# A change to a kernel

A Trainium2 kernel in raw Bass. Each change is traced through the code before it is run; then its result is given, and at the end why.

## The inputs

The reference program's inputs, by name, type and shape:

~~~text
x: float32 [3125, 256]
src: int32 [50000]
dst: int32 [50000]
edge_attr_2: float32 [50000, 2]
edge_type_2: int32 [50000]
L0_gnn_W_forward: float32 [64, 256]
L0_gnn_W_reverse: float32 [64, 256]
L0_gnn_attn_forward: float32 [1, 4, 64]
L0_mix_Wq: float32 [256, 256]
L0_mix_Wkv: float32 [512, 256]
L0_mix_Wproj: float32 [256, 256]
L0_mix_bproj: float32 [256]
L0_ffn_router_w1: float32 [256, 128]
L0_ffn_router_b1: float32 [128]
L0_ffn_router_w2: float32 [128, 6]
L0_ffn_router_b2: float32 [6]
L0_ffn_expert_w1: float32 [6, 256, 256]
L0_ffn_expert_b1: float32 [6, 256]
L0_ffn_expert_w2: float32 [6, 256, 256]
L0_ffn_expert_b2: float32 [6, 256]
L0_ffn_expert_w3: float32 [6, 256, 256]
L0_ffn_expert_b3: float32 [6, 256]
L1_gnn_Wq: float32 [256, 256]
L1_gnn_bq: float32 [256]
L1_gnn_Wk: float32 [256, 256]
L1_gnn_bk: float32 [256]
L1_gnn_Wv: float32 [256, 256]
L1_gnn_bv: float32 [256]
L1_gnn_Wo: float32 [256, 256]
L1_gnn_bo: float32 [256]
L1_mix_W_qkv: float32 [256, 384]
L1_mix_W_out: float32 [128, 256]
L1_mix_b_out: float32 [256]
L1_ffn_attention_mask: float32 [8, 1, 1, 128]
L1_ffn_wr: float32 [256, 1]
L1_ffn_br: float32 [1]
L1_ffn_w1: float32 [256, 1024]
L1_ffn_b1: float32 [1024]
L1_ffn_w2: float32 [1024, 256]
L1_ffn_b2: float32 [256]
L2_gnn_W_rel: float32 [2, 256, 256]
L2_gnn_b_rel: float32 [2, 256]
L2_gnn_W_ih: float32 [1024, 256]
L2_gnn_b_ih: float32 [1024]
L2_gnn_b_hh: float32 [1024]
L2_gnn_W1: float32 [128, 256]
L2_gnn_b1: float32 [128]
L2_gnn_W2: float32 [128, 128]
L2_gnn_b2: float32 [128]
L2_gnn_W3: float32 [256, 128]
L2_gnn_b3: float32 [256]
L2_mix_Wqkv: float32 [256, 768]
L2_mix_Wout: float32 [256, 256]
L2_mix_gamma: float32 [256]
L2_ffn_router_w: float32 [8, 256]
L2_ffn_w1: float32 [8, 256, 256]
L2_ffn_b1: float32 [8, 256]
L2_ffn_w2: float32 [8, 256, 256]
L2_ffn_b2: float32 [8, 256]
L3_gnn_W1: float32 [256, 256]
L3_gnn_a_src1: float32 [4, 64]
L3_gnn_a_dst1: float32 [4, 64]
L3_gnn_b1: float32 [256]
L3_gnn_W2: float32 [256, 256]
L3_gnn_a_src2: float32 [1, 256]
L3_gnn_a_dst2: float32 [1, 256]
L3_gnn_b2: float32 [256]
L3_mix_Wq: float32 [256, 256]
L3_mix_Wk: float32 [256, 256]
L3_mix_Wv: float32 [256, 256]
L3_mix_Wm: float32 [256, 256]
L3_mix_W1: float32 [512, 512]
L3_mix_W2: float32 [512, 256]
L3_mix_g1: float32 [256]
L3_mix_b1: float32 [256]
L3_mix_g2: float32 [256]
L3_mix_b2: float32 [256]
L3_ffn_gate_w: float32 [256, 8]
L3_ffn_gate_b: float32 [8]
L3_ffn_w1: float32 [8, 256, 1024]
L3_ffn_b1: float32 [8, 1024]
L3_ffn_w2: float32 [8, 1024, 256]
L3_ffn_b2: float32 [8, 256]
~~~

## The kernel

This version passes the check below. Parts that the changes do not touch are left out, as marked.

~~~python
from contextlib import ExitStack, contextmanager
import numpy as np
import concourse.bass as bass
from concourse import mybir
F32 = mybir.dt.float32
BF16 = mybir.dt.bfloat16
I32 = mybir.dt.int32
U32 = mybir.dt.uint32
ALU = mybir.AluOpType
ACT = mybir.ActivationFunctionType
X = mybir.AxisListType.X
DVE_ONLY = [mybir.EngineType.DVE]
PE_ONLY = [mybir.EngineType.PE]
ds = bass.ds
P = 128
# ... lines 16 to 28 left out
SB = 8
ST = -(-(E // P + NT) // (2 * SB)) * 2 * SB
# ... lines 31 to 36 left out
        self.eng, self.sem, self.base, self.k = eng, sem, 0, 0
    def __call__(self, ins, meanwhile=None):
# ... lines 39 to 57 left out
class Stage:
    def __init__(self, kit, name):
        self.kit, self.nc, self.name = kit, kit.nc, name
# ... lines 61 to 63 left out
    def sb(self, name, shape, dt=F32):
        return self.ctx.enter_context(self.nc.sbuf_tensor(f"{self.name}_{name}", shape, dt))
    def ps(self, name, shape, dt=F32):
        return self.ctx.enter_context(self.nc.psum_tensor(f"{self.name}_{name}", shape, dt))
    def sem(self, name):
        s = self.nc.alloc_semaphore(f"{self.name}_{name}")
        self.sems.append(s)
        return s
# ... lines 72 to 76 left out
def bcast(ap, n, at):
    shape = list(ap.shape)
    shape.insert(at, n)
    return ap.unsqueeze(at).to_broadcast(shape)
def rank_edges(kit, name, orders, room):
# ... lines 82 to 84 left out
    with Stage(kit, name) as s:
# ... lines 86 to 103 left out
        after = s.sb("after", [P, NT])
# ... lines 105 to 121 left out
        loaded, blanked, blank_set, dve_chain = (s.sem(n) for n in ("loaded", "blanked", "blank_set", "dve_chain"))
        scattered = [s.sem(f"scattered{b}") for b in range(4)]
        cast, hot, histogram, totals, prefix, based, begins = ({} for _ in range(7))
# ... lines 125 to 292 left out
            def _(pool):
                pool.wait_ge(recorded[0], 6)
                pool.wait_ge(blanked, 2 * 16 * (ST // 32))
                scatter_slots(pool, orders[0], scattered, placed[0])
# ... lines 297 to 309 left out
NB = ST // SB
SEQ = 2 * SB + 1
def prepare(kit, name, slots, to, heads, directed):
    nc = kit.nc
    chunks = [(c, min(P, ST - c)) for c in range(0, ST, P)]
    with Stage(kit, name) as s:
# ... lines 316 to 318 left out
        lo = s.sb("lo", [P, ST])
# ... lines 320 to 327 left out
        through = s.sb("through", [1, ST])
# ... lines 329 to 333 left out
        loaded, keyed, copied, rowed, turned, walled, stored, chain = (
            s.sem(n) for n in ("loaded", "keyed", "copied", "rowed", "turned", "walled", "stored", "chain"))
# ... lines 336 to 402 left out
def sum_pass(kit, name, order, row_table, acc):
    nc = kit.nc
    F = row_table.shape[1]
    RING = 4
    TURNS = NB // RING
    buckets = order["buckets"]
    with Stage(kit, name) as s:
# ... lines 410 to 418 stand in the diff
            def _(sp):
                sp.dma_start(index[:], order["rel"]).then_inc(loaded, 16)
                sp.dma_start(lo[:], order["lo"]).then_inc(loaded, 16)
                sp.wait_ge(loaded, 32)
            @block.gpsimd
            def _(pool):
                pool.wait_ge(loaded, 32)
                for n in range(NB):
                    if n >= RING:
                        pool.wait_ge(summed, (n - RING + 1) * SB)
                    for k in range(SB):
                        t = n * SB + k
                        pool.indirect_dma_start(
                            rows[:, n % RING, k, :], None, row_table,
                            bass.IndirectOffsetOnAxis(index[:, t:t + 1].bitcast(U32), 0)).then_inc(gathered[n % RING], 16)
            @block.tensor
            def _(pe):
                with pe.Fori(0, TURNS) as i:
                    for u in range(RING):
                        n = i * RING + u
                        pe.wait_ge(hotted, n + 1)
# ... lines 440 to 458 stand in the diff
                        for k in range(SB):
                            dve.wait_ge(summed, n * SB + (k + 1))
# ... lines 461 to 467 stand in the diff
    W = V + 1
    F = H * W
    M = F + H
    R = SB * H
    KW = D if kind == "dot" else 0
    keyed = kind != "dual"
    RW = row_table.shape[1]
    RWS = RW if kind == "dual" else KW + M
    LAG = 1 if kind == "dot" else 2
    RING = LAG + 2
    UNROLL = 6 if RING == 3 else 4
# ... lines 479 to 485 stand in the diff
    act_heads = {"dual": 3, "dot": 0, "add": 2 if H > 1 else 1}[kind]
    buckets = order["buckets"]
# ... lines 488 to 490 left out
    KEYS = RING * H
    with Stage(kit, name) as s:
        index = s.sb("index", [P, ST], I32)
        lo = s.sb("lo", [P, ST])
        last = s.sb("last", [P, ST])
        rows = s.sb("rows", [P, RING, SB, RWS])
        hot = s.sb("hot", [P, RING, SB, P])
# ... lines 498 to 518 left out
        if keyed:
            lo_rows = s.sb("lo_rows", [P, 2, SB * P], BF16)
            hot_t = s.sb("hot_t", [P, 2, SB * P], F32 if kind == "dot" else BF16)
            lined = [s.sem(f"lined{b}") for b in range(2)]
        if kind == "dot":
            ps_key = s.ps("ps_key", [P, 2, 512])
            asked = s.sb("asked", [P, SB, KW])
            spread = s.sem("spread")
        if kind == "add":
            key_sum = s.sb("key_sum", [P, R])
# ... lines 529 to 545 stand in the diff
            return rhs[:, c % RING] if kind == "dual" else rows[:, c % RING, :, KW:KW + M]
        def parts(c):
            return values(c)[:, :, 0:F].rearrange("p k (h w) -> p k h w", h=H)
# ... lines 549 to 559 left out
        with nc.Block() as block:
            @block.sync
            def _(sp):
                n = 3
                sp.dma_start(index[:], order["other"]).then_inc(loaded, 16)
                sp.dma_start(lo[:], order["lo"]).then_inc(loaded, 16)
# ... lines 566 to 583 left out
            def _(pool):
                pool.wait_ge(loaded, 64 if kind == "dual" else 48)
                for n in range(NB):
                    if n >= RING and kind == "dual":
                        pool.wait_ge(used, n - RING + 1)
                    for k in range(SB):
                        t = n * SB + k
                        if n >= RING and kind != "dual":
                            pool.wait_ge(summed, (n - RING) * SB + k + 1)
                        pool.indirect_dma_start(
                            rows[:, n % RING, k, 0:RW], None, row_table,
                            bass.IndirectOffsetOnAxis(index[:, t:t + 1].bitcast(U32), 0)).then_inc(gathered[n % RING], 16)
            @block.vector
# ... lines 597 to 605 stand in the diff
                        dve.wait_ge(expanded, (n - 1) * (SB // 2 if kind == "dot" else 2))
                    v.tensor_scalar(hot_t[:, c % 2, :], lo_rows[:, c % 2, :], kit.node[:, 0:1], None,
                                    ALU.is_equal).then_inc(columns_hot, 1)
                def score_rows(n, c, ring_turn):
                    g = rows[:, c % RING]
                    out = by_head(score)
                    dve.wait_ge(gathered[c % RING], ring_turn * (16 * SB) + 16 * SB)
                    if kind == "dot":
# ... lines 614 to 616 left out
                        if c >= 1:
                            dve.wait_ge(lowered, n)
                        v.tensor_reduce(out, g[:, :, 0:KW].rearrange("p k (h v) -> p k h v", h=H), X,
# ... lines 620 to 625 stand in the diff
                        link(v.tensor_reduce(key_sum[:].rearrange("p (k h) -> p k h", h=H), parts3, X, ALU.add))
                        link(v.tensor_tensor(out, g[:, :, F:M], key_sum[:].rearrange("p (k h) -> p k h", h=H), ALU.add))
                        v.scalar_tensor_tensor(out=score, in0=score, scalar=0.2, in1=score, op0=ALU.mult,
                                               op1=ALU.max).then_inc(scored, 1)
                    if kind == "dual":
                        if c >= 2:
                            dve.wait_ge(weighed_act, n - 1)
# ... lines 633 to 680 left out
                def weigh(n, c):
# ... lines 682 to 685 left out
                    scale = bcast(parts(c)[:, :, act_heads:H, V], V, 3)
# ... lines 687 to 695 left out
                def merge(n, c, r, tiles):
                    for k in tiles:
                        dve.wait_ge(summed, n * SB + (k + 1))
                        if k == 0:
                            dve.wait_ge(rescaled, n + 1)
                        else:
                            dve.wait_ge(merged, n * SB + (k + BANKS))
                        a = acc[:, ds(r[k], 1), :].squeeze(1)
                        v.tensor_tensor(a, ps_sum[:, (c * SB + k) % BANKS, 0:M], a, ALU.add).then_inc(merged, 1)
                def step(n, c, ring_turn, wall_turn):
                    new, old = c < NB, c >= LAG
                    m, d = n - LAG, c - LAG
                    if new:
                        score_rows(n, c, ring_turn)
                    if old:
                        r = nc.values_load_multi_w_load_instructions(
                            buckets[:, ds(m * SB, SB)], engines=DVE_ONLY, min_val=0, max_val=NT - 1,
                            skip_runtime_bounds_check_because="a count of 1 to NT buckets begun, less one")[1]
                        rescale(m, d, r)
# ... lines 715 to 722 stand in the diff
                        weigh(n - 1, c - 1)
                    if new:
                        chain_maxima(n, c)
                    if old:
                        merge(m, d, r, (1, 2))
                    if new:
# ... lines 729 to 737 left out
                    if old:
                        merge(m, d, r, (6, 7) if LAG == 1 and new else (5, 6, 7))
# ... lines 740 to 742 left out
                link(v.memset(chain_wall[:, :, H * SEQ:H * SEQ + 1], -BIG))
                link(v.memset(minus[:], -1.0))
# ... lines 745 to 751 stand in the diff
                links = 5 + {"dual": 2, "add": 2, "dot": 0}[kind]
                steps(lambda count: link.loop(count, UNROLL * links), step)
            @block.tensor
            def _(pe):
# ... lines 756 to 759 left out
                def expand_keys(n, c, r, j):
                    pe.wait_ge(columns_hot, n + 1)
                    if c:
                        pe.wait_ge(scored, n)
                    for k in range(4 * j, 4 * j + 4):
                        ins = nc.tensor.matmul(ps_c[:, KEYS + k * PARTS:KEYS + (k + 1) * PARTS], hot_t[:, c % 2, k * P:(k + 1) * P],
                                               key_rows[:, ds(r[k], 1), :].squeeze(1), start=True, stop=True)
                    ins.then_inc(expanded, 1)
                def expand_pair(n, c, r, j):
                    pe.wait_ge(columns_hot, n + 1)
                    if c or j >= 2:
                        pe.wait_ge(spread, n * (SB // 2) + (j - 1))
                    for k in (2 * j, 2 * j + 1):
                        ins = nc.tensor.matmul(ps_key[:, j % 2, (k % 2) * D:(k % 2 + 1) * D], hot_t[:, c % 2, k * P:(k + 1) * P],
                                               key_rows[:, ds(r[k], 1), :].squeeze(1), start=True, stop=True)
                    ins.then_inc(expanded, 1)
# ... lines 776 to 778 left out
                def stay_busy(count):
                    for _ in range(count):
                        nc.tensor.matmul(ps_idle[:], idle[:, 0:P], idle[:, 0:512], start=True, stop=True)
# ... lines 782 to 799 left out
                def spread_factor(n, c):
                    at_ = (c % RING) * H
                    to = ps_c[:, at_:at_ + H]
                    pe.wait_ge(fell, n + 1)
# ... lines 804 to 814 stand in the diff
                                pe.wait_ge(weighed_act, n + 1)
                            if act_heads < H:
                                pe.wait_ge(weighed_dve, n + 1)
                        pe.wait_ge(merged, n * SB + (k + 1))
                        nc.tensor.matmul(ps_sum[:, (c * SB + k) % BANKS, 0:M], hot[:, c % RING, k, :], values(c)[:, k, :],
                                         start=True, stop=True).then_inc(summed, 1)
                def step(n, c, ring_turn, wall_turn):
                    new, old, more = c < NB, c >= LAG, keyed and c + 1 < NB
                    m, d = n - LAG, c - LAG
                    later = kind == "dot" and c + 2 < NB
                    if more and kind == "dot":
                        r = 4 * [None] + list(key_registers(n + 1, 4, 4))
                    elif more:
                        r = key_registers(n + 1)
# ... lines 829 to 879 stand in the diff
                            expand_pair(n + 2, c + 2, r, j)
                if keyed:
                    r = key_registers(0)
                    for j in range(4 if kind == "dot" else 2):
                        if kind == "dot":
                            expand_pair(0, 0, r, j)
                        else:
                            expand_keys(0, 0, r, j)
                if kind == "dot":
                    r = key_registers(1, 0, 4)
                    for j in (0, 1):
                        expand_pair(1, 1, r, j)
# ... lines 892 to 897 stand in the diff
                        act.wait_ge(used, n)
                    nc.scalar.copy(asked[:, 2 * j:2 * j + 2, :].rearrange("p k w -> p (k w)"),
                                   ps_key[:, j % 2, :]).then_inc(spread, 1)
                def fall_factor(n, c):
                    act.wait_ge(chained, n * 3 + 3)
                    if c:
                        act.wait_ge(factored, n)
                    nc.scalar.activation(factor[:], fall[:], ACT.Exp).then_inc(raised, 1)
                    act.wait_ge(raised, n + 1)
                    nc.scalar.activation(factor[:], factor[:], ACT.Identity, bias=minus[:]).then_inc(fell, 1)
                def weights(n, c):
                    act.wait_ge(lowered, n + 1)
                    if kind == "dual" and c >= RING:
                        act.wait_ge(summed, (n - (RING - 1)) * SB)
                    nc.scalar.activation(parts(c)[:, :, :, V], by_head(shifted[:]), ACT.Exp).then_inc(weighted, 1)
                def weigh(n, c):
# ... lines 914 to 916 left out
                    for k in range(SB):
                        for h in range(act_heads):
                            out = parts(c)[:, k, h, 0:V]
                            src = msg[:, c % 2, k, 0:V] if kind == "dual" else out
                            ins = nc.scalar.activation(out, src, ACT.Copy, scale=parts(c)[:, k, h, V:V + 1])
# ... lines 922 to 939 stand in the diff
                steps(lambda count: act.Fori(0, count), step)
def at(buf, f, c):
# ... lines 942 to 945 left out
def layernorm(kit, name, src, dst, gamma=None, beta=None, add_to=None):
# ... lines 947 to 956 left out
        averaged, centred, squared, spread, rooted, inverted, sent, normed, chain = (
            s.sem(n) for n in ("averaged", "centred", "squared", "spread", "rooted", "inverted", "sent", "normed", "chain"))
# ... lines 959 to 989 left out
            def _(act):
                for c in range(NC):
                    act.wait_ge(centred, c + 1)
                    if c >= 2:
                        act.wait_ge(spread, c - 1)
                    nc.scalar.activation(square[:, c % 2], chunk(dst, c), ACT.Square).then_inc(squared, 1)
                act.wait_ge(spread, NC)
                nc.scalar.activation(root[:], ps_var[0:NC, 0:CW], ACT.Sqrt, bias=kit.eps[0:NC, :]).then_inc(rooted, 1)
# ... lines 998 to 1022 left out
    def __init__(self, w, src, dst, bias=None, func="linear", add=False, blocks=None, scale=1.0,
                 floor=0.0, plus=0.0, other=None):
        self.floor, self.plus, self.other = floor, plus, other
        self.w, self.src, self.dst, self.bias, self.func, self.add = w, src, dst, bias, func, add
        self.ins = sum(x.shape[1] for x in (src if isinstance(src, tuple) else (src,)))
        self.outs = blocks or w.shape[2] // P
        self.scale = scale
# ... lines 1030 to 1032 left out
def layers(kit, name, stack, loads=(), last=None):
# ... lines 1034 to 1038 left out
    with Stage(kit, name) as s:
# ... lines 1040 to 1042 left out
        loaded, made_act, taken_act, made_dve, taken_dve, lowered, raised, chain = (
            s.sem(n) for n in ("loaded", "made_act", "taken_act", "made_dve", "taken_dve", "lowered", "raised", "chain"))
        with nc.Block() as block:
            @block.sync
            def _(sp):
                for to, frm in loads:
                    sp.dma_start(to, frm).then_inc(loaded, 16)
                if loads:
                    sp.wait_ge(loaded, 16 * len(loads))
# ... lines 1052 to 1077 left out
            def _(act):
# ... lines 1079 to 1083 left out
                with act.Fori(0, NC) as c:
                    a = d = e = 0
                    for y in stack:
                        for o in range(y.outs):
                            if not y.dve:
                                act.wait_ge(made_act, c * acts + (a + 1))
                                nc.scalar.activation(y.dst[:, o, :], ps_act[:, a % 4, 0:CW], y.func,
                                                     bias=y.bias[:, o:o + 1] if y.bias is not None else 0.0,
                                                     scale=y.scale).then_inc(taken_act, 1)
                                a += 1
                            else:
                                d += 1
                                if y.func == "elu1":
# ... lines 1097 to 1101 left out
                                    nc.scalar.activation(power[:, e % 2, :], ps_dve[:, (d - 1) % 4, 0:CW], ACT.Relu,
                                                         scale=-1.0).then_inc(lowered, 1)
                                    act.wait_ge(lowered, c * elus + (e + 1))
                                    nc.scalar.activation(power[:, e % 2, :], power[:, e % 2, :], ACT.Exp,
                                                         scale=-1.0).then_inc(raised, 1)
# ... lines 1107 to 1147 left out
def turn_rows(kit, name, rows, dst, add=False, bias=None):
    nc = kit.nc
    W = min(P, rows.shape[2])
# ... lines 1151 to 1202 left out
def rows_of(kit, name, groups, finish, loads=(), sink=None, links=0, setup=None):
# ... lines 1204 to 1210 left out
        ps = [s.ps(f"ps{j}", [P, 2, 512]) for j in range(len(groups))]
        loaded, staged, made, taken, chain, set_up = (
            s.sem(n) for n in ("loaded", "staged", "made", "taken", "chain", "set_up"))
# ... lines 1214 to 1288 left out
def context(kit, name, ksrc, wk, vsrc, wv, halves, out, elu, den=None, col_scale=None, scale=1.0):
# ... lines 1290 to 1293 left out
    with Stage(kit, name) as s:
# ... lines 1295 to 1303 left out
        staged, made, lowered, raised, taken, summed, set_up, chain, ready = (
# ... lines 1305 to 1401 left out
def soft_keys(kit, name, kt, total):
    nc = kit.nc
    halves = kt.shape[1]
    with Stage(kit, name) as s:
        top = s.sb("top", [P, halves])
        neg = s.sb("neg", [P, halves])
        maxed, raised, chain = s.sem("maxed"), s.sem("raised"), s.sem("chain")
        with nc.Block() as block:
            @block.vector
            def _(dve):
                link = Chain(dve, chain)
                link(nc.vector.tensor_reduce(top[:], kt[:, :, 0:N], X, ALU.max))
                nc.vector.tensor_scalar(neg[:], top[:], -1.0, None, ALU.mult).then_inc(maxed, 1)
            @block.scalar
            def _(act):
                act.wait_ge(maxed, 1)
                for h in range(halves):
                    nc.scalar.activation(kt[:, h, 0:N], kt[:, h, 0:N], ACT.Exp, bias=neg[:, h:h + 1],
                                         accum_out=total[:, h:h + 1]).then_inc(raised, 1)
def top_two(kit, name, logits, experts, comb, probs_weight):
    nc = kit.nc
    E_ = experts
    with Stage(kit, name) as s:
# ... lines 1425 to 1431 left out
        ready, raised, chain = s.sem("ready"), s.sem("raised"), s.sem("chain")
        with nc.Block() as block:
            @block.scalar
            def _(act):
                act.wait_ge(ready, 1)
                nc.scalar.activation(p[:], p[:], ACT.Exp).then_inc(raised, 1)
                if not probs_weight:
                    act.wait_ge(ready, 2)
                    nc.scalar.activation(t[:], t[:], ACT.Exp).then_inc(raised, 1)
# ... lines 1441 to 1476 left out
def experts(kit, name, xnt, x, weights, biases, last_bias, comb_t, func, to_scatter=None):
# ... lines 1478 to 1484 left out
    with Stage(kit, name) as s:
# ... lines 1486 to 1493 left out
        with nc.Block() as block:
            @block.gpsimd
            def _(pool):
                if to_scatter:
                    scatter_slots(pool, to_scatter, scattered)
# ... lines 1499 to 1541 left out
            def _(act):
                act.sem_inc(taken, 4)
                with act.Fori(0, NC) as c:
                    for e in range(EX):
                        for l in range(hid):
                            for o in range(HB):
# ... lines 1548 to 1551 left out
                                nc.scalar.activation(hidden[l][:, e % B, o, :], ps_h[:, a % 4, 0:CW], func,
                                                     bias=biases[l][:, e, o:o + 1]).then_inc(taken, 1)
# ... lines 1554 to 1570 left out
        rows = s.sb("rows", [64, 2, D])
        a = s.sb("a", [64, 4])
        ps = s.ps("ps", [P, 4, 4])
        loaded, made, placed = s.sem("loaded"), s.sem("made"), s.sem("placed")
        with nc.Block() as block:
            @block.sync
            def _(sp):
                sp.dma_start(rows[:], w_rows).then_inc(loaded, 16)
                sp.dma_start(a[:], attn_t).then_inc(loaded, 16)
                sp.dma_start(w_pair[:, :, 0:64], kit.dram["L0_w_fwd"]).then_inc(loaded, 16)
                sp.dma_start(w_pair[:, :, 68:132], kit.dram["L0_w_rev"]).then_inc(loaded, 16)
                sp.wait_ge(loaded, 64)
            @block.tensor
            def _(pe):
                pe.wait_ge(loaded, 64)
                for d in range(2):
                    for f in range(2):
                        ins = nc.tensor.matmul(ps[:, 2 * d + f, :], rows[:, d, f * P:(f + 1) * P], a[:], start=True,
                                               stop=True)
                ins.then_inc(made, 1)
            @block.vector
            def _(dve):
                dve.wait_ge(made, 1)
                for d in range(2):
                    nc.vector.tensor_copy(w_pair[:, :, 68 * d + 64:68 * d + 68], ps[:, 2 * d:2 * d + 2, :])
def finish_directed(kit, name, acc, out):
    nc = kit.nc
    H, V = 4, 65
    with Stage(kit, name) as s:
# ... lines 1600 to 1608 left out
        maxed, turned, spread, fallen, raised, chain, all_max = (
# ... lines 1610 to 1633 left out
            def _(pe):
                pe.wait_ge(maxed, 1)
                nc.tensor.transpose(ps_t[0:H, 0:P], top[:], kit.ident[:]).then_inc(turned, 1)
                pe.wait_ge(all_max, 1)
                nc.tensor.matmul(ps_b[:, 0:H], kit.ones[0:H, :], diag[:], start=True, stop=True).then_inc(spread, 1)
            @block.scalar
            def _(act):
                act.wait_ge(fallen, 1)
                nc.scalar.activation(f[:], f[:], ACT.Exp).then_inc(raised, 1)
def finish_softmax(kit, name, acc, heads, width, out, own_score=None, own_dram=None):
    nc = kit.nc
    H, V = heads, width
    with Stage(kit, name) as s:
        z = s.sb("z", [P, NT, H])
        if own_dram is not None:
            own = s.sb("own", [P, NT, H * V])
            new = s.sb("new", [P, NT, H])
            mx = s.sb("mx", [P, NT, H])
            fall = s.sb("fall", [P, 2, NT, H])
        loaded, fallen, raised, chain = (s.sem(n) for n in ("loaded", "fallen", "raised", "chain"))
        with nc.Block() as block:
            @block.sync
            def _(sp):
                if own_dram is not None:
                    sp.dma_start(own[:], own_dram[0:NP, 0:H * V].rearrange("(t p) w -> p t w", p=P)
                                 ).then_inc(loaded, 16)
                    sp.wait_ge(loaded, 16)
            @block.scalar
            def _(act):
                if own_dram is not None:
                    act.wait_ge(fallen, 1)
                    nc.scalar.activation(fall[:], fall[:], ACT.Exp).then_inc(raised, 1)
# ... lines 1666 to 1701 left out
        loaded, cleared, compared, counted, own, chain = (
            s.sem(n) for n in ("loaded", "cleared", "compared", "counted", "own", "chain"))
        with nc.Block() as block:
            @block.sync
            def _(sp):
                sp.dma_start(real[:], kit.dram["node_real"]).then_inc(loaded, 16)
                sp.wait_ge(loaded, 16)
            @block.gpsimd
            def _(pool):
                nc.gpsimd.memset(comb_t, 0.0).then_inc(cleared, 1)
            @block.tensor
            def _(pe):
                for t in range(NT):
                    pe.wait_ge(compared, upto[t])
                    for j, (c, w) in enumerate(banks):
                        ins = nc.tensor.matmul(ps_rank[0:1, j, 0:w], ones_b[:], beaten[:, t % 3, c:c + w],
                                               start=t == 0, stop=t == NT - 1)
                    ins.then_inc(counted, 1)
# ... lines 1720 to 1755 left out
def gates(kit, name, agg, w, bias, hn):
    nc = kit.nc
    with Stage(kit, name) as s:
# ... lines 1759 to 1761 left out
        ps = s.ps("ps", [P, 6, 512])
# ... lines 1763 to 1765 left out
        with nc.Block() as block:
            @block.tensor
            def _(pe):
                with pe.Fori(0, NC) as c:
                    for o in range(6):
                        pe.wait_ge(taken, c * 6 + (o + 1))
                        for f in range(2):
                            ins = nc.tensor.matmul(ps[:, o, 0:CW], w[:, f, o * P:(o + 1) * P],
                                                   agg[:, f, ds(c * CW, CW)], start=f == 0, stop=f == 1)
                        ins.then_inc(made, 1)
            @block.scalar
            def _(act):
                act.sem_inc(taken, 6)
                act.wait_ge(celled, 1)
                with act.Fori(0, NC) as c:
                    for o in range(6):
# ... lines 1782 to 1784 left out
                        nc.scalar.activation(gate[:, o, :], ps[:, o, 0:CW], ACT.Tanh if o in (2, 3) else ACT.Sigmoid,
                                             bias=b[:, o:o + 1]).then_inc(taken, 1)
# ... lines 1787 to 1804 left out
        lowered, raised, divided, chain = (s.sem(n) for n in ("lowered", "raised", "divided", "chain"))
# ... lines 1806 to 1832 left out
            def _(act):
                def one(t, u):
                    act.wait_ge(lowered, t + 1)
                    nc.scalar.activation(e[:, u, :], shifted[:, u, :], ACT.Exp).then_inc(raised, 1)
                with act.Fori(0, PAIRS) as i:
                    one(i * 2, 0)
                    one(i * 2 + 1, 1)
                one(NT - 1, 0)
# ... lines 1841 to 1862 left out
        loaded, ready, raised, chosen, counted, chain = (
            s.sem(n) for n in ("loaded", "ready", "raised", "chosen", "counted", "chain"))
        with nc.Block() as block:
            @block.sync
            def _(sp):
                sp.dma_start(spare[:], kit.dram["node_spare"]).then_inc(loaded, 16)
                sp.dma_start(real[:], kit.dram["node_real"]).then_inc(loaded, 16)
                sp.wait_ge(loaded, 32)
            @block.scalar
            def _(act):
                act.wait_ge(ready, 1)
                nc.scalar.activation(p[:], p[:], ACT.Exp).then_inc(raised, 1)
            @block.tensor
            def _(pe):
                pe.wait_ge(chosen, 1)
                flat = one[:].rearrange("p t e -> p (t e)")
                nc.tensor.matmul(ps_in[:, 0:NT * E_], kit.later[:], flat, start=True, stop=True)
                nc.tensor.matmul(ps_all[:, 0:NT * E_], kit.ones[:], flat, start=True, stop=True).then_inc(counted, 1)
# ... lines 1881 to 1918 left out
def move_rows(kit, name, rows, table, place, scatter, blank=None):
# ... lines 1920 to 1926 left out
            def _(dve):
                nc.vector.memset(zero[:], 0.0).then_inc(cleared, 1)
            @block.sync
            def _(sp):
                sp.wait_ge(cleared, 1)
                if scatter:
                    n = table.shape[0] * D // (P * 2048)
                    for j in range(n):
                        sp.dma_start(table[j * 1024:(j + 1) * 1024, :].rearrange("(p a) d -> p (a d)", p=P),
                                     zero[:]).then_inc(cleaned, 16)
                    sp.wait_ge(cleaned, 16 * n)
# ... lines 1938 to 1960 left out
        rows = s.sb("rows", [P, 2, CAPT, D])
# ... lines 1962 to 1964 left out
        loaded = [s.sem(f"loaded{b}") for b in range(2)]
        stored = [s.sem(f"stored{b}") for b in range(2)]
        turned, copied, made, taken, summed, written = (
            s.sem(n) for n in ("turned", "copied", "made", "taken", "summed", "written"))
# ... lines 1969 to 2053 left out
            def _(dve):
                nc.vector.tensor_tensor(rows, rows, bcast(scale, rows.shape[2], 2), ALU.mult)
def constants(kit, ctx):
    nc = kit.nc
    kit.ident = ctx.enter_context(nc.sbuf_tensor("ident", [P, P], F32))
    kit.iota = ctx.enter_context(nc.sbuf_tensor("iota", [P, P], F32))
    kit.earlier = ctx.enter_context(nc.sbuf_tensor("earlier", [P, P], F32))
    kit.later = ctx.enter_context(nc.sbuf_tensor("later", [P, P], F32))
    kit.tile_no = ctx.enter_context(nc.sbuf_tensor("tile_no", [P, ST], F32))
    kit.ones = ctx.enter_context(nc.sbuf_tensor("ones", [P, P], F32))
    kit.mean = ctx.enter_context(nc.sbuf_tensor("mean", [P, P], F32))
    kit.mean_to = ctx.enter_context(nc.sbuf_tensor("mean_to", [P, NC, NC], F32))
    kit.node = ctx.enter_context(nc.sbuf_tensor("node", [P, 1], F32))
    kit.eps = ctx.enter_context(nc.sbuf_tensor("eps", [P, 1], F32))
    kit.heads = ctx.enter_context(nc.sbuf_tensor("heads", [P, P], F32))
    kit.pick = ctx.enter_context(nc.sbuf_tensor("pick", [P, 8, P], F32))
    with Stage(kit, "constants") as s:
        loaded, filled, cleared = s.sem("loaded"), s.sem("filled"), s.sem("cleared")
        with nc.Block() as block:
            @block.sync
            def _(sp):
                for name, to in (("ident", kit.ident), ("iota", kit.iota), ("earlier", kit.earlier),
                                 ("later", kit.later), ("tile_no", kit.tile_no), ("heads", kit.heads), ("pick", kit.pick), ("node", kit.node)):
                    sp.dma_start(to[:], kit.dram[name]).then_inc(loaded, 16)
                sp.wait_ge(loaded, 16 * 8)
            @block.vector
            def _(dve):
                nc.vector.memset(kit.ones[:], 1.0).then_inc(filled, 1)
                nc.vector.memset(kit.mean[:], 1.0 / D).then_inc(filled, 1)
                nc.vector.memset(kit.eps[:], 1e-5).then_inc(filled, 1)
                nc.vector.memset(kit.mean_to[:], 0.0).then_inc(cleared, 1)
                dve.wait_ge(cleared, 1)
                nc.vector.memset(kit.mean_to[:].rearrange("p a b -> p (a b)")[:, 0:NC * NC:NC + 1], 1.0 / D
                                 ).then_inc(filled, 1)
# ... lines 2088 to 2090 left out
        loaded = s.sem("loaded")
        with nc.Block() as block:
            @block.sync
            def _(sp):
                for to, frm in pairs:
                    sp.dma_start(to, frm).then_inc(loaded, 16)
                sp.wait_ge(loaded, 16 * len(pairs))
# ... lines 2098 to 2102 left out
            def _(dve):
                nc.vector.memset(buf, 0.0)
def add_in(kit, name, x, other, bias=None):
# ... lines 2106 to 2109 left out
            def _(dve):
                for f in range(2):
                    nc.vector.scalar_tensor_tensor(out=x[:, f, :], in0=other[:, f, :],
                                                   scalar=bias[:, f:f + 1] if bias is not None else 0.0,
                                                   in1=x[:, f, :], op0=ALU.add, op1=ALU.add)
# ... lines 2115 to 2119 left out
            def _(dve):
                for f in range(2):
                    nc.vector.tensor_scalar(x[:, f, :], x[:, f, :], gamma[:, f:f + 1], beta[:, f:f + 1], ALU.mult,
                                            ALU.add)
# ... lines 2124 to 2127 left out
        low, raised, chain = s.sem("low"), s.sem("raised"), s.sem("chain")
# ... lines 2129 to 2140 left out
            def _(act):
                for f in range(2):
                    act.wait_ge(low, f + 1)
                    nc.scalar.activation(e[:, f, :], e[:, f, :], ACT.Exp).then_inc(raised, 1)
class Memory:
    def __init__(self, kit):
        self.kit, self.ctx = kit, ExitStack()
    def __enter__(self):
        return self
    def __call__(self, name, shape, dt=F32):
        return self.ctx.enter_context(self.kit.nc.sbuf_tensor(name, shape, dt))[:]
# ... lines 2152 to 2168 left out
        def sink(sp, t, u, extra, sem=None):
# ... lines 2170 to 2177 left out
        rows = m("L0_rows", [P, NT, D])
# ... lines 2179 to 2226 left out
        def sink(sp, t, u, extra, sem=None):
# ... lines 2228 to 2234 left out
        rows = m("L1_rows", [P, NT, D])
# ... lines 2236 to 2314 left out
def attend(kit, name, j, heads, src, order, table, rows):
    nc = kit.nc
    V = D // heads + 1
    F = heads * V
# ... lines 2319 to 2352 left out
        chain = s.sem("chain")
        with nc.Block() as block:
            @block.vector
            def _(dve):
                link = Chain(dve, chain)
                v = nc.vector
                link(v.tensor_copy(parts[0], value))
                link(v.tensor_tensor(left[:], value, parts[0], ALU.subtract))
                link(v.tensor_copy(parts[1], left[:]))
                link(v.tensor_tensor(left[:], left[:], parts[1], ALU.subtract))
                link(v.tensor_copy(parts[2], left[:]))
# ... lines 2364 to 2366 left out
        chain = s.sem("chain")
        with nc.Block() as block:
            @block.vector
            def _(dve):
                link = Chain(dve, chain)
                link(nc.vector.tensor_tensor(out, a, b, ALU.add))
                nc.vector.scalar_tensor_tensor(out=out, in0=out, scalar=0.2, in1=out, op0=ALU.mult, op1=ALU.max)
# ... lines 2374 to 2377 left out
        rows, gb1, gb2 = m("L3_rows", [P, NT, D]), *m.loaded("L3_gb1", "L3_gb2")
# ... lines 2379 to 2401 left out
        back, scale = m("L3_back", [P, NT], U32), m("L3_scale", [P, NT])
# ... lines 2403 to 2413 left out
        rows = m("L3_taken", [P, NT, D])
# ... lines 2415 to 2428 left out
    kit = Kit(nc, dram)
# ... lines 2430 to 2485 left out
    o["iota"] = np.tile(r.astype(np.float32), (P, 1))
# ... lines 2487 to 2587 left out
~~~

## The check

Each version is built for the chip and then run in the instruction-level simulator with its race detector on. The run must end, and the outputs must be finite and agree with the reference within bounds. A version can fail by a data race, a semaphore race, a deadlock, NaN or inf, wrong values, a read of memory that it has not written, or a refusal by the build. The simulator fills memory that was never written with NaN and refuses most reads of bytes that still belong to an earlier tile.

## Change 1, to the kernel above

~~~diff
--- before.py
+++ after.py
@@ -410,9 +410,9 @@
         index = s.sb("index", [P, ST], I32)
         lo = s.sb("lo", [P, ST])
         rows = s.sb("rows", [P, RING, SB, F])
-        hot = s.sb("hot", [P, 2, SB, P])
+        hot = s.sb("hot", [P, RING, SB, P])
         ps_sum = s.ps("ps_sum", [P, 4, 512])
-        loaded, hotted, summed, merged = (s.sem(n) for n in ("loaded", "hotted", "summed", "merged"))
+        loaded, apart, hotted, summed, merged = (s.sem(n) for n in ("loaded", "apart", "hotted", "summed", "merged"))
         gathered = [s.sem(f"gathered{b}") for b in range(RING)]
         with nc.Block() as block:
             @block.sync
@@ -440,19 +440,32 @@
                         pe.wait_ge(gathered[u], i * (16 * SB) + 16 * SB)
                         for k in range(SB):
                             pe.wait_ge(merged, n * SB + (k + 1))
-                            nc.tensor.matmul(ps_sum[:, k % 4, 0:F], hot[:, u % 2, k, :], rows[:, u, k, :],
+                            nc.tensor.matmul(ps_sum[:, k % 4, 0:F], hot[:, u, k, :], rows[:, u, k, :],
                                              start=True, stop=True).then_inc(summed, 1)
-            @block.vector
-            def _(dve):
+            @block.scalar
+            def _(act):
+                act.wait_ge(loaded, 32)
                 def hots(n, u):
-                    nc.vector.tensor_tensor(hot[:, u % 2], bcast(kit.iota[:], SB, 1),
-                                            bcast(lo[:, ds(n * SB, SB)], P, 2), ALU.is_equal).then_inc(hotted, 1)
+                    for k in range(SB):
+                        ins = nc.scalar.activation(hot[:, u, k, :], kit.iota[:], ACT.Abs, scale=-1.0,
+                                                   bias=lo[:, ds(n * SB + k, 1)])
+                    ins.then_inc(apart, 1)
+                    act.wait_ge(apart, n + 1)
+                    nc.scalar.activation(hot[:, u], hot[:, u], ACT.Relu, scale=-1.0,
+                                         bias=kit.ones[:, 0:1]).then_inc(hotted, 1)
+                for u in range(RING):
+                    hots(u, u)
+                with act.Fori(0, TURNS - 1) as i:
+                    for u in range(RING):
+                        act.wait_ge(summed, i * (RING * SB) + (u + 1) * SB)
+                        hots(i * RING + RING + u, u)
+            @block.vector
+            def _(dve):
                 nc.vector.memset(acc[:], 0.0).then_inc(merged, 4)
                 dve.wait_ge(loaded, 32)
                 with dve.Fori(0, TURNS) as i:
                     for u in range(RING):
                         n = i * RING + u
-                        hots(n, u)
                         r = nc.values_load_multi_w_load_instructions(
                             buckets[:, ds(n * SB, SB)], engines=DVE_ONLY, min_val=0, max_val=NT - 1,
                             skip_runtime_bounds_check_because="a count of 1 to NT buckets begun, less one")[1]
@@ -461,7 +474,7 @@
                             dve.wait_ge(merged, n * SB + (k + 4))
                             a = acc[:, ds(r[k], 1), :].squeeze(1)
                             nc.vector.tensor_tensor(a, ps_sum[:, k % 4, 0:F], a, ALU.add).then_inc(merged, 1)
-FILLS = {'dual': 2, 'dot': 2, 'add': 1}
+IDLE = {"dual": (4, 3, 3, 2), "dot": (0, 2, 3, 1), "add": (1, 3, 3, 2)}
 def edge_pass(kit, name, kind, order, row_table, key_rows, heads, width, acc):
     nc = kit.nc
     H, V = heads, width
@@ -479,7 +492,7 @@
     BEGIN = 4
     BANKS = 3 if kind == "dot" else 4
     AHEAD = 2 if kind == "dot" else 1
-    FILL = FILLS[kind]
+    AT_SCORE, AT_ROWS, AT_CHAIN, AT_BACK = IDLE[kind]
     PARTS = 3 * H
     HALF = RW // 2
     assert (NB - BEGIN) % UNROLL == 0 and UNROLL * SB % BANKS == 0
@@ -529,17 +542,16 @@
         ps_sum = s.ps("ps_sum", [P, BANKS, 512])
         ps_a = s.ps("ps_a", [P, 512])
         ps_c = s.ps("ps_c", [P, 512])
-        if FILL:
-            ps_idle = s.ps("ps_idle", [P, 512])
-            idle = kit.pick[:].rearrange("p e n -> p (e n)").bitcast(BF16)
+        ps_idle = s.ps("ps_idle", [P, 512])
+        idle = kit.pick[:].rearrange("p e n -> p (e n)").bitcast(BF16)
         loaded, hotted, columns_hot, expanded, used = (
             s.sem(n) for n in ("loaded", "hotted", "columns_hot", "expanded", "used"))
         scored, turned, maxed, rowed, chained, fell, factored = (
             s.sem(n) for n in ("scored", "turned", "maxed", "rowed", "chained", "fell", "factored"))
         columned, widened, returned, lowered, listed, weighted = (
             s.sem(n) for n in ("columned", "widened", "returned", "lowered", "listed", "weighted"))
-        weighed_act, weighed_dve, summed, merged, rescaled, raised, chain = (
-            s.sem(n) for n in ("weighed_act", "weighed_dve", "summed", "merged", "rescaled", "raised", "chain"))
+        weighed_act, weighed_dve, summed, merged, rescaled, raised, apart, chain = (
+            s.sem(n) for n in ("weighed_act", "weighed_dve", "summed", "merged", "rescaled", "raised", "apart", "chain"))
         gathered = [s.sem(f"gathered{b}") for b in range(RING)]
         walled = [s.sem(f"walled{b}") for b in range(2)]
         def values(c):
@@ -597,9 +609,6 @@
             def _(dve):
                 link = Chain(dve, chain)
                 v = nc.vector
-                def hots(n, c):
-                    v.tensor_tensor(hot[:, c % RING], bcast(kit.iota[:], SB, 1), bcast(lo[:, ds(n * SB, SB)], P, 2),
-                                    ALU.is_equal).then_inc(hotted, 1)
                 def hot_columns(n, c, turn):
                     dve.wait_ge(lined[c % 2], turn * 16 + 16)
                     if c >= 2:
@@ -620,6 +629,8 @@
                                         ALU.add).then_inc(scored, 1)
                     if kind == "add":
                         dve.wait_ge(expanded, n * 2 + 2)
+                        if c >= 1:
+                            dve.wait_ge(factored, n)
                         if c >= 1:
                             dve.wait_ge(lowered, n)
                         parts3 = ps_c[:, KEYS:KEYS + 3 * R].rearrange("p (k h three) -> p k h three", h=H, three=3)
@@ -715,8 +726,6 @@
                         merge(m, d, r, (0,))
                     if new:
                         tile_maxima(n, c, wall_turn)
-                    if c + 1 < NB:
-                        hots(n + 1, c + 1)
                     if keyed and c + AHEAD < NB:
                         hot_columns(n + AHEAD, c + AHEAD, wall_turn + (AHEAD + c % 2) // 2)
                     if LAG == 2 and 1 <= c <= NB:
@@ -745,7 +754,6 @@
                 v.memset(acc[:], 0.0).then_inc(merged, BANKS)
                 dve.wait_ge(loaded, 64 if kind == "dual" else 48)
                 dve.wait_ge(merged, BANKS)
-                hots(0, 0)
                 if keyed:
                     for c in range(AHEAD):
                         hot_columns(c, c, 0)
@@ -804,11 +812,13 @@
                     if c >= LAG:
                         pe.wait_ge(rescaled, n - (LAG - 1))
                     begin = hot[0:1, c % RING, 0, :]
+                    pe.wait_ge(hotted, n + 1)
                     nc.tensor.matmul(to, kit.ones[0:1, :], kit.ones[0:1, 0:H], start=True, stop=False)
                     nc.tensor.matmul(to, begin, factor[:], start=False, stop=True).then_inc(factored, 1)
                 def sums(n, c, tiles):
                     for k in tiles:
                         if k == 0:
+                            pe.wait_ge(hotted, n + 1)
                             pe.wait_ge(listed, n + 1)
                             pe.wait_ge(weighted, n + 1)
                             if act_heads:
@@ -829,51 +839,29 @@
                     def add(*tiles):
                         if old:
                             sums(m, d, tiles)
-                    def expand(*halves_):
-                        for j in halves_:
-                            if more and kind == "add":
-                                expand_keys(n + 1, c + 1, r, j)
-                    stay_busy(FILL)
+                    add(*range(BANKS))
+                    if kind == "dot" and more:
+                        expand_pair(n + 1, c + 1, r, 2)
+                        expand_pair(n + 1, c + 1, r, 3)
+                    stay_busy(AT_SCORE)
                     if new:
                         turn_scores(n, c)
-                    stay_busy(FILL)
-                    add(0, 1)
-                    if kind == "dual":
-                        add(2, 3)
-                    stay_busy(FILL)
+                    stay_busy(AT_ROWS)
                     if new:
                         row_maxima(n, c)
-                    if kind != "dual":
-                        add(2)
-                    else:
-                        add(4)
-                    stay_busy(FILL)
+                    add(BANKS)
+                    stay_busy(AT_CHAIN)
+                    if more and kind == "add":
+                        expand_keys(n + 1, c + 1, r, 0)
+                        expand_keys(n + 1, c + 1, r, 1)
                     if new:
                         column_maxima(n, c)
-                    stay_busy(FILL)
-                    if kind == "dot" and more:
-                        expand_pair(n + 1, c + 1, r, 2)
-                    if kind == "add":
-                        add(3, 4)
-                    if kind == "dual":
-                        add(5, 6)
-                        stay_busy(FILL)
-                    expand(0)
+                    add(BANKS + 1, BANKS + 2)
+                    stay_busy(AT_BACK)
                     if new:
                         turn_back(n, c)
-                    if kind == "dot":
-                        add(3, 4)
-                    if kind != "dual":
-                        add(5)
-                    if new:
                         spread_factor(n, c)
-                    expand(1)
-                    if kind == "dot" and more:
-                        expand_pair(n + 1, c + 1, r, 3)
-                    if kind == "dual":
-                        add(7)
-                    else:
-                        add(6, 7)
+                    add(*range(BANKS + 3, SB))
                     if later:
                         r = key_registers(n + 2, 0, 4)
                         for j in (0, 1):
@@ -892,6 +880,17 @@
                 steps(lambda count: pe.Fori(0, count), step)
             @block.scalar
             def _(act):
+                def hots(n, c):
+                    if c >= RING:
+                        act.wait_ge(summed, (n - RING + 1) * SB)
+                        act.wait_ge(factored, n - RING + 1)
+                    for k in range(SB):
+                        ins = nc.scalar.activation(hot[:, c % RING, k, :], kit.iota[:], ACT.Abs, scale=-1.0,
+                                                   bias=lo[:, ds(n * SB + k, 1)])
+                    ins.then_inc(apart, 1)
+                    act.wait_ge(apart, n + 1)
+                    nc.scalar.activation(hot[:, c % RING], hot[:, c % RING], ACT.Relu, scale=-1.0,
+                                         bias=kit.ones[:, 0:1]).then_inc(hotted, 1)
                 def copy_asked(n, c, j):
                     act.wait_ge(expanded, n * (SB // 2) + (j + 1))
                     if c:
@@ -922,18 +921,16 @@
                     ins.then_inc(weighed_act, 1)
                 def step(n, c, ring_turn, wall_turn):
                     if kind == "dot" and c + 1 < NB:
-                        for j in (0, 1):
+                        for j in range(4):
                             copy_asked(n + 1, c + 1, j)
                     if c < NB:
                         fall_factor(n, c)
-                    if kind == "dot" and c + 1 < NB:
-                        copy_asked(n + 1, c + 1, 2)
-                    if c < NB:
                         weights(n, c)
                         weigh(n, c)
-                    if kind == "dot":
-                        if c + 1 < NB:
-                            copy_asked(n + 1, c + 1, 3)
+                    if c + 1 < NB:
+                        hots(n + 1, c + 1)
+                act.wait_ge(loaded, 64 if kind == "dual" else 48)
+                hots(0, 0)
                 if kind == "dot":
                     for j in range(4):
                         copy_asked(0, 0, j)
~~~

### Trace

1. Hunks in order.
 - sum_pass: `hot` goes from 2 to RING=4 slots; semaphore `apart` is new; `hots` moves from `nc.vector` to `nc.scalar`; the PE reads `hot[:, u]`.
 - edge_pass setup: IDLE counts replace FILLS; `ps_idle` and `idle` become unconditional; `apart` is new.
 - edge_pass DVE: `hots` is removed; for "add", `score_rows` gains `wait_ge(factored, n)`.
 - edge_pass PE: `wait_ge(hotted, n + 1)` in `spread_factor` and `sums`; the step is reordered.
 - edge_pass ACT: `hots` is added with waits on `summed` and `factored`; `copy_asked` is regrouped.

2. Arithmetic. `Abs` with scale -1 and bias lo gives |lo - iota|; `Relu` with scale -1 and bias 1 gives 1 where equal and 0 for any other integer. The Trainium skill's ScalarE page gives func(scale*in+bias), with [128,1] pointer operands, so `lo[:, ds(..., 1)]` and `kit.ones[:, 0:1]` are legal. Abs and relu are named there as filler in every table set, so Exp is not lost. Output is SBUF fp32, 128 or 1024 elements. Closed.

3. sum_pass hand run. Are slots reused too early? The prologue fills batches 0 to 3. At i=0, u=0 the wait is `summed >= 8` (batch 0 done), then batch 4 goes into slot 0. At i=1, u=2 the wait is 32+24=56, batches 0 to 6 done, and batch 10 goes into slot 2, last used by 6. The last trip, i=TURNS-2, u=3, writes batch NB-1. `apart` is n+1 after the eighth Abs, and ScalarE is strict FIFO, so the Relu sees all eight. The PE waits `hotted, n + 1`. `lo` is covered by ACT's wait of `loaded` 32. Growth is 8 KiB per partition; the total cannot be formed. Closed.

4. edge_pass slot reuse. `hots(n+1)` closes ACT step n. With RING=4, batch 4 waits `summed` (4-3)*8=8 and `factored` 1: batch 0's matmuls and its `begin` read are finished. With RING=3 (dot), batch 3 waits 8 and 1, batch 10 waits 64 and 8, covering batch 7 in the same slot. Batch 0 waits only `loaded`, 64 or 48, matching n=3 DMAs and the dual total. Both printed PE readers wait `hotted`, in `spread_factor` and at k == 0. Closed by those lines.

5. Can ACT's new wait deadlock? ACT step n needs batch n+1-RING summed. For LAG=2, RING=4 that is batch n-3, summed in PE step n-1. For dot it is n-2, also PE step n-1. That step needs `fell` n, raised in ACT step n-1, before the current wait. No cycle.

6. Summing first in the PE step. `add(*range(BANKS))` now precedes `turn_scores(n)`. For k<BANKS the `merged` wait is m*8+k+1, met by the initial BANKS plus merges of earlier batches: with m=5, k=3, it is 44, and 4+40 is available. `weighed_dve` for LAG=2 needs m=n-2, and `weigh(n - 1, c - 1)` runs in DVE step n, so m was weighed in step n-1. For dot, m=n-1, and the merge list's special case for LAG 1 suggests weighing in step n-1, but that line and the increment of `listed` are left out; nothing printed makes either depend on `turn_scores(n)`.

7. Later sums. `add(BANKS)` needs m*8+BANKS+1, so merge 0, which DVE runs before `tile_maxima`. `add(BANKS+1, BANKS+2)` needs merges 1 and 2, which DVE runs right after `chain_maxima`, itself before the PE's `column_maxima` result is needed. The last group needs merge 3 for add/dual, and 3 and 4 for dot. Does any merge now wait on a later sum? For dot, 3, 4 and 5 moved ahead of `turn_back`; for add, 3 moved to the front, 4 to after `row_maxima`, 5 and 6 ahead of `turn_back`; for dual only 0 to 3 moved forward. No sum moved later, so no merge waits longer in program order.

8. dot pairs. `expand_pair(n+1, .., 2)` waits `columns_hot` n+2, given by `hot_columns` two ahead in DVE step n-1, and `spread` (n+1)*4+1, which is `copy_asked(n+1, 0)`, now first in ACT step n. That copy waits `used` n+1, from `score_rows(n)` at the top of DVE step n (its increment is left out). Pair 3 needs one more copy, also at the front. All four copies now precede `fall_factor(n)`; they need pairs 2 and 3, which now precede `turn_scores(n)`, so no loop passes through `chained`. The order of `expanded` stays 0,1,2,3 per batch. `ps_key` bank j%2 is rewritten only after the copy two before it. The register list `r` is replaced only at the end.

9. add and bank `ps_c`. `expand_keys(n+1)`, both halves, now precedes `spread_factor(n)`. Can DVE read keys while the factor matmuls write the same bank? Formerly the second half followed the factor matmuls. Now `score_rows(n+1)` waits `expanded`, which no longer implies them, but the new `dve.wait_ge(factored, n)` does: at batch 5 it requires factor batches 0 to 4. The PSUM page of the Trainium skill makes a same-bank access an error, so this line is essential.

10. The opposite direction: could the earlier `expand_keys(n+1)` write while `rescale(m)` reads `ps_c`? The PE has just passed `add(BANKS)`, whose `merged` wait implies merge 0 of m, and that merge waits `rescaled, n + 1` for its own batch. With no old batch there is no rescale. The key reads of `score_rows(n)` precede `scored` n+1, awaited by `expand_keys`. Its `columns_hot` n+2 comes from `hot_columns(n+1)` in DVE step n, ahead of `chain_maxima` and of the PE's wait for it. `start=True` in `expand_keys` clears accumulate bits, but the two factor matmuls stay adjacent, so their sum is intact.

11. `rescale(n-1)` in the next DVE step for LAG=2 against `spread_factor(n)`: the final merge of tile 7 waits for a sum issued after `spread_factor`, and matmuls complete in order per the skill. For add the `factored` wait also covers the first steps; for dual the relevant order there is unchanged and the rescale waits are left out.

12. PSUM count: dot 2+3+1+1+1=8 banks, others 7; all kinds had nonzero FILL before, so nothing grows. Removing DVE `hots` drops no `link`, so the chain count stands.

13. Weighing: no failure was found. The riskiest new access is the DVE read of the key columns in `ps_c` beside `spread_factor`, closed by `dve.wait_ge(factored, n)`. What remains is unseen readers of `hot` and the place of `listed`. The forecast is a pass.

Verdict before the run: it passes the check (chance of passing: 80 in 100).

### Result

The version passed the check. It also gave the right result on a Trainium2 chip.

## Why change 1 passed

A near version failed with a data race:

~~~text
PsumBankConflict: PSUM bank conflict (core 0): DVE READ(L3a_edges_ps_c) and the earlier PE WRITE(L3a_edges_ps_c) both use PSUM bank 5, partitions 0-31, and nothing orders them: the earlier instruction is PE instruction #12200 and engine DVE is only synchronized with PE instructions through #12198.
Prior Instruction I-33529 :  PE Matmult out=[dt.float32@L3a_edges_ps_c_set:[[512, 128], [1, 4]]] in=[dt.float32@L3a_edges_factor_set:[[4, 1], [1, 4]], dt.float32@L3a_edges_hot_set:[[4096, 1], [1, 128]]] start_tensor_calc=False stop_tensor_calc=True tile_size=(32, 128) tile_position=(0, 0)  update:S[L3a_edges_factored]++1
[cut]
~~~

From that version to this one:

~~~diff
--- before.py
+++ after.py
@@ -630,4 +630,6 @@
                     if kind == "add":
                         dve.wait_ge(expanded, n * 2 + 2)
+                        if c >= 1:
+                            dve.wait_ge(factored, n)
                         if c >= 1:
                             dve.wait_ge(lowered, n)
~~~

The place most easily broken is PSUM tensor `ps_c` in the "add" pass. The PE writes both the expanded keys and the two matmuls of `spread_factor` there, while DVE reads the keys in `score_rows`.

Change 1 issues both `expand_keys(n + 1, c + 1, r, 0)` and `expand_keys(n + 1, c + 1, r, 1)` before `spread_factor(n, c)`. Before the change, `expand(1)` stood after `spread_factor(n, c)`, so DVE's `dve.wait_ge(expanded, n * 2 + 2)` for the next batch implied that the previous factor matmuls were done. With the new order it no longer does. The line that restores the order is the new `dve.wait_ge(factored, n)`: at batch n it requires the factor matmuls of batches 0 to n-1.

The near version lacks exactly that wait. Its message names a DVE read of `L3a_edges_ps_c` against PE #12200, a matmul from `factor` and `hot` that updates `L3a_edges_factored`, with DVE synchronized only through #12198. PE #12200 is the second matmul of `spread_factor`. Both use bank 5, partitions 0-31.

The deciding rule is in the PSUM page of the Trainium skill: two engines on one bank and quadrant at once collide, whatever the columns. The message applies it as an ordering demand.

The printed `hot` readers on the PE are covered by `pe.wait_ge(hotted, n + 1)`.

The trace in hindsight. The forecast was right. Step 9 decided it: it saw that `expanded` stopped implying the factor matmuls and that the new `factored` wait replaces it, at batch 5 covering batches 0 to 4. The near version's message confirms that pair.

The recounted waits hold: 8, 56, 64 with 8, and 44 in step 6.

Step 6 rested on left-out lines for `listed` and for the dot `weigh`, step 8 on the increment of `used`, and step 11 on the dual rescale waits. The clean run settles those doubts for the simulator, and the chip gave the right result.

To carry over. When matmuls that feed a semaphore are moved ahead of other matmuls into the same PSUM bank, check whether a reader on another engine relied on that semaphore to cover the ones left behind, and look for an explicit wait that replaces it.
